# A change to a kernel

A Trainium2 kernel in Tile. Each change is traced through the code before it is run; then its result is given, and at the end why.

## The inputs

From the reference program:

~~~python
kernel_name = 'mk_macaron_d2_jaxref_r8_3ea459'
~~~

The reference program's inputs, by name, type and shape:

~~~text
L0_attn_hidden_states: float32 [4, 512, 256]
L0_attn_Wq: float32 [256, 256]
L0_attn_Wk: float32 [256, 256]
L0_attn_Wv: float32 [256, 256]
L0_attn_Wo: float32 [256, 256]
L0_ffn_wq_gate: int32 [704, 256]
L0_ffn_s_gate: float32 [704]
L0_ffn_wq_up: int32 [704, 256]
L0_ffn_s_up: float32 [704]
L0_ffn_wq_down: int32 [256, 704]
L0_ffn_s_down: float32 [256]
L1_attn_Wq: float32 [256, 256]
L1_attn_Wkv: float32 [256, 128]
L1_attn_Wo: float32 [256, 256]
L1_attn_bo: float32 [256]
L1_ffn_w1: float32 [704, 256]
L1_ffn_w2: float32 [704, 256]
L1_ffn_w3: float32 [256, 704]
~~~

## The kernel

This version passes the check below.

~~~python
from contextlib import ExitStack
import numpy as np
import concourse.bass as bass
import concourse.tile as tile
from concourse import mybir
from concourse.masks import make_identity
from concourse._compat import with_exitstack
F32 = mybir.dt.float32
FR = mybir.dt.float32r
BF = mybir.dt.bfloat16
I32 = mybir.dt.int32
AF = mybir.ActivationFunctionType
ALU = mybir.AluOpType
AX = mybir.AxisListType
PSUM = bass.MemoryType.PSUM
NB = 4
T = 512
NC = 4
D = 256
HID = 704
NMT = 11
EPS_LN = 1e-5
EPS_Q = 1e-8
PLAN = {
    "lnw": 0.048, "dw": 0.02, "va": -3.2452, "w1": (3.5346, 5.1402, 5.179, 5.8036), "la": 9.696, "lo": 16.587,
    "F000": (-4.7797, -3.9955, 0.5991, 0.6131), "F010": (-2.4824, -1.3829, 0.446, 0.02),
    "F020": (-1.3638, -1.0988, 0.2537, 0.02), "F030": (0.0651, 4.5821, 0.553, 0.052),
    "F001": (5.7086, 7.3629, 0.5108, 0.546), "F100": (8.4238, 9.8336, 0.177, -0.008),
    "F011": (10.2798, 11.4356, 0.4612, -0.091), "F110": (12.5985, 13.3474, 0.4119, 0),
    "F021": (13.7131, 15.2214, 0.181, 0.6814), "F120": (16.1663, 17.4558, 0.1237, 0.057),
    "F031": (17.7281, 19.4342, 0.1794, 0.3572), "F130": (20.6779, 21.4536, 0.097, 0.191),
    "F101": (22.2195, 24.7748, 0.25, 0.0563), "F111": (25.133, 28.5272, 0.2253, 0.8704),
    "F121": (30.2389, 31.997, 0.3174, 0.35), "F131": (32.8792, 33.14, 0.45, -0.035),
    "q": (-5.5246, -4.6753, -4.4543, -3.8, -3.9803, -3.4013),
    "q0": (-2.587, -2.298, -2.236, -1.8988, -1.881, -2.3788),
    "q1": (-0.8449, -0.4249, -0.5049, 0.0611, -0.5218, 0.7637), "fill0": -1.2442, "fill": 0.044,
    "p1": (0.0032, 1.0032), "p10": (-1.1381, -0.5831), "p11": (-0.4778, -0.4629), "p2": (-0.017, 0.963),
    "post": (4.1284, 4.1912), "f2": 0.0459,
}
NEG = -1e30
AFTER = mybir.DependencyInfo(mybir.DependencyClass.Sync, mybir.DependencyReason.DATA)
FLOOR = -3e38
NMM, NSC, NOV = 3, 4, 1
NP, NTMP, NRT, NH, NH5 = 6, 4, 4, 5, 1
VS = 17
@with_exitstack
def macaron(ctx, tc, x, gu0, wd0, s0, sd0, wa0, wq1, wkv1, wo1, bo1, gu1, wd1,
            cs, krow, qrow, out):
    nc = tc.nc
    V, S, G, PE, SY = nc.vector, nc.scalar, nc.gpsimd, nc.tensor, nc.sync
    con = ctx.enter_context(tc.tile_pool(name="con", bufs=1))
    wrk = ctx.enter_context(tc.tile_pool(name="wrk", bufs=2))
    drp = ctx.enter_context(tc.tile_pool(name="drp", bufs=2, space=bass.MemoryType.DRAM))
    pmm = ctx.enter_context(tc.tile_pool(name="pmm", bufs=NMM, space=PSUM))
    psc = ctx.enter_context(tc.tile_pool(name="psc", bufs=NSC, space=PSUM))
    pov = ctx.enter_context(tc.tile_pool(name="pov", bufs=NOV, space=PSUM))
    X = [con.tile([128, NC, D], F32, name=f"X{b}") for b in range(NB)]
    def load_x(b):
        for c2 in range(2) if b == 0 else ():
            SY.dma_start(X[b][:, 2 * c2:2 * c2 + 2], x[b, 256 * c2:256 * c2 + 256].rearrange("(c p) d -> p c d", p=128))
        if b:
            SY.dma_start(X[b], x[b].rearrange("(c p) d -> p c d", p=128))
    load_x(0)
    wtile = con.tile([128, T], BF, name="wtile")
    V.memset(wtile, 0.0)
    warm = con.tile([128, 1], F32, name="warm")
    G.memset(warm, 0.0)
    S.activation(warm, warm, AF.Silu)
    ident = con.tile([128, 128], F32, name="ident")
    make_identity(nc, ident)
    identb = con.tile([128, 128], BF, name="identb")
    V.tensor_copy(identb, ident)
    mask = con.tile([128, T], BF, name="mask")
    G.memset(mask, 0.0)
    G.affine_select(mask[:, T - 128:T], mask[:, T - 128:T], pattern=[[-1, 128]], compare_op=ALU.is_ge,
                    fill=NEG, base=0, channel_multiplier=1)
    maskT = con.tile([128, 128], BF, name="maskT")
    G.memset(maskT, 0.0)
    G.affine_select(maskT, maskT, pattern=[[1, 128]], compare_op=ALU.is_ge, fill=NEG,
                    base=0, channel_multiplier=-1)
    pw = con.tile([128, NC], F32, name="pw")
    G.memset(pw, -0.5)
    pw_ = pov.tile([128, T], F32, tag="o", name="pwarm")
    for i in range(16):
        PE.matmul(pw_, wtile[:, 0:128], wtile, start=True, stop=True)
    GU = [con.tile([128, 2, 2, HID], FR, name=f"GU{i}") for i in range(2)]
    WD = [con.tile([128, 6, D], FR, name=f"WD{i}") for i in range(2)]
    s0t = con.tile([128, 12], F32, name="s0t")
    sgh = con.tile([128, 6], F32, name="sgh")
    sgu = con.tile([128, 6], F32, name="sgu")
    su2 = con.tile([128, 6], F32, name="su2")
    sdt = con.tile([128, D], F32, name="sdt")
    H2 = HID // 2
    def shift(i, dst, w):
        if i:
            S.activation(dst, w, AF.Copy, bias=-128.0)
        else:
            V.tensor_scalar(dst, w, -128.0, None, ALU.add)
    def load_ffn0():
        for h in range(2):
            for k in range(2):
                for i in range(2):
                    w = wrk.tile([128, T], I32, tag=("hh", "hl")[i], name=f"gus{k}{i}{h}", bufs=NH)[:, 0:H2]
                    (SY if i else S).dma_start(w, gu0[:, k, i, h * H2:h * H2 + H2])
                    shift(i, GU[0][:, k, i, h * H2:h * H2 + H2], w)
        SY.dma_start(s0t, s0)
        SY.dma_start(sdt, sd0.rearrange("(o d) -> o d", o=1).to_broadcast([128, D]))
        V.tensor_scalar(sgh, s0t[:, 0:6], 0.5, None, ALU.mult)
        V.tensor_scalar(su2, s0t[:, 6:12], 2.0, None, ALU.mult)
        V.tensor_tensor(sgu, s0t[:, 0:6], s0t[:, 6:12], ALU.mult)
        G.tensor_scalar(sdt, sdt, 0.25, None, ALU.mult)
        for k in range(3):
            w = wrk.tile([128, 2, D], I32, tag="P", name=f"wds{k}", bufs=NP)
            SY.dma_start(w, wd0[:, 2 * k:2 * k + 2])
            shift(0, WD[0][:, 2 * k:2 * k + 2], w)
    ab = con.tile([128, 12], F32, name="absum")
    sm = con.tile([128, 4], F32, name="abs3")
    thr = con.tile([128, 6], F32, name="thr")
    def ffn1_pieces():
        for i in range(2):
            for k in range(2):
                for h in range(2):
                    yield i, gu1[:, k, i, h * H2:h * H2 + H2], GU[1][:, k, i, h * H2:h * H2 + H2]
        for j in range(3):
            yield 2, wd1[:, 2 * j:2 * j + 2], WD[1][:, 2 * j:2 * j + 2]
    def piece(src, nm):
        n = int(np.prod(src.shape[1:]))
        w = wrk.tile([128, T], F32, tag="tmp", name=nm, bufs=NTMP)[:, 0:n]
        if len(src.shape) == 3:
            w = w.rearrange("p (k d) -> p k d", d=D)
        SY.dma_start(w, src)
        return w
    def load_ffn1():
        def sums(n, i, src):
            def f():
                if n == 0:
                    G.memset(ab, 0.0)
                w = piece(src, f"ws{n}")
                for k, v in enumerate([w] if n < 10 else [w[:, 0], w[0:64, 1]]):
                    S.activation(v, v, AF.Abs, accum_out=ab[0:v.shape[0], n + k:n + k + 1])
            return f
        def level():
            V.tensor_reduce(sm[:, 0:2], ab[:, 0:8].rearrange("p (i n) -> p i n", i=2), AX.X, ALU.add)
            V.tensor_reduce(sm[:, 2:3], ab[:, 8:12], AX.X, ALU.add)
            pg = pmm.tile([128, 512], F32, tag="mm", name="pgam")
            ones = wrk.tile([128, T], F32, tag="tmp", name="ones", bufs=NTMP)[:, 0:128]
            G.memset(ones, 1.0)
            PE.matmul(pg[:, 0:3], ones, sm[:, 0:3], start=True, stop=True)
            V.tensor_scalar(thr[:, 0:3], pg[:, 0:3], 1.0 / (HID * D), EPS_Q, ALU.mult, ALU.add)
            V.tensor_scalar(thr[:, 3:6], thr[:, 0:3], -0.5, None, ALU.mult)
            V.tensor_scalar(thr[:, 0:3], thr[:, 0:3], 0.5, None, ALU.mult)
        def quant(n, i, src, dst):
            def f():
                w = piece(src, f"wq{n}")
                G.tensor_scalar(dst, w, thr[:, 3 + i:4 + i], None, ALU.is_lt)
                V.scalar_tensor_tensor(dst, w, thr[:, i:i + 1], dst.bitcast(F32), ALU.is_gt, ALU.subtract)
            return f
        ps = list(ffn1_pieces())
        return ([sums(n, i, s) for n, (i, s, d) in enumerate(ps)] + [level] +
                [quant(n, i, s, d) for n, (i, s, d) in enumerate(ps)])
    def split(dst, src):
        S.copy(dst[0], src)
        G.tensor_tensor(dst[1], src, dst[0].bitcast(F32), ALU.subtract)
    cst = con.tile([128, 2, T], F32, name="cst")
    bot = con.tile([128, D], F32, name="bot")
    WA = {}
    ws0 = []
    def fetch_attn0(hs):
        if 0 in hs:
            SY.dma_start(cst, cs)
        for h in hs:
            w = wrk.tile([128, 2, D], F32, tag="P", name=f"wa0s{h}", bufs=NP)
            SY.dma_start(w, wa0[:, h])
            ws0.append(w)
    def load_attn0():
        WA[0] = []
        for h in range(4):
            if h == 3:
                fetch_attn0((3,))
            w = ws0[h]
            d = con.tile([128, 2, 2, D], FR, tag=f"wa{h}", name=f"wa0{h}", bufs=1)
            split([d[:, i] for i in range(2)], w)
            WA[0].append(d)
    def load_attn1(hs):
        if not WA.get(1):
            WA[1] = [None] * 4
            SY.dma_start(bot, bo1.rearrange("(o d) -> o d", o=1).to_broadcast([128, D]))
        for h in hs:
            src, n = ((wq1, D), (wkv1, 128), None, (wo1, D))[h]
            w = piece(src, f"w1s{h}") if n == D else wrk.tile([128, T], F32, tag="tmp", name=f"w1s{h}", bufs=NTMP)
            if n != D:
                w = w[:, 0:2 * n].rearrange("p (k d) -> p k d", d=n)
                SY.dma_start(w, src)
            d = con.tile([128, 2, 2, n], FR, tag=f"wa{h}", name=f"wa1{h}", bufs=1)
            split([d[:, i] for i in range(2)], w)
            WA[1][h] = d
    Qs = [con.tile([128, 4, T], BF, name=f"Qs{i}") for i in range(4)]
    Ks = [con.tile([128, 4, T], BF, name=f"Ks{i}") for i in range(4)]
    VA = [con.tile([128, NC, 16 * VS + 16], F32, name=f"VA{i}") for i in range(2)]
    def va_pads():
        for v in VA:
            G.memset(v, 0.0)
            G.memset(v[:, :, 0:16 * VS].rearrange("p c (h e) -> p c h e", e=VS)[:, :, :, 16:17], 1.0)
    def layernorm(b, tag, xt, nb, first=False, halves=False):
        o = {}
        xn = [None] * NC
        def stats(c0, n):
            mv = wrk.tile([128, NC, 2], F32, tag="mv", name=f"mv{tag}{c0}")[:, 0:n]
            rs = o["rs"] = wrk.tile([128, NC], F32, tag="rs", name=f"rs{tag}{c0}")[:, 0:n]
            for i in range(n):
                bs = wrk.tile([128, 6], F32, tag="bs", name=f"bs{tag}{c0 + i}", bufs=4)
                V.bn_stats(bs, X[b][:, c0 + i])
                V.bn_aggr(mv[:, i], bs)
            V.tensor_scalar(rs, mv[:, :, 1], EPS_LN, None, ALU.add)
            mr = o["mr"] = wrk.tile([128, NC], F32, tag="mr", name=f"mr{tag}{c0}")[:, 0:n]
            if not first:
                V.tensor_scalar(mr, mv[:, :, 0], -1.0, None, ALU.mult)
            G.tensor_tensor(rs, rs, pw[:, 0:n], ALU.pow)
            if not first:
                G.tensor_tensor(mr, mr, rs, ALU.mult)
            o["mv"] = mv
        def half(c2):
            def f():
                cs2 = range(2 * c2, 2 * c2 + 2)
                if c2 == 0:
                    o["h"] = wrk.tile([128, 2, T], FR, tag=xt + "h", name=f"xh{tag}", bufs=nb)
                    o["l"] = wrk.tile([128, 2, T], FR, tag=xt + "l", name=f"xl{tag}", bufs=nb)
                if first or halves:
                    stats(2 * c2, 2)
                elif c2 == 0:
                    stats(0, NC)
                mv, rs, mr = o["mv"], o["rs"], o["mr"]
                for c in cs2:
                    i = c % 2 if first or halves else c
                    xn[c] = wrk.tile([128, D], F32, tag="xn", name=f"xn{tag}{c}", bufs=4)
                    if first:
                        V.tensor_scalar(xn[c], X[b][:, c], mv[:, i, 0:1], rs[:, i:i + 1], ALU.subtract, ALU.mult)
                    else:
                        S.activation(xn[c], X[b][:, c], AF.Identity, bias=mr[:, i:i + 1], scale=rs[:, i:i + 1])
                p = pmm.tile([128, 2, D], F32, tag="mm", name=f"lt{tag}{c2}")
                for k in range(2):
                    for c in cs2:
                        PE.transpose(p[:, k, c % 2 * 128:c % 2 * 128 + 128], xn[c][:, k * 128:(k + 1) * 128], ident)
                xh = o["h"][:, :, 256 * c2:256 * c2 + 256]
                S.copy(xh, p)
                V.tensor_tensor(o["l"][:, :, 256 * c2:256 * c2 + 256], p, xh.bitcast(F32), ALU.subtract)
            return f
        return [half(0), half(1)], o
    def ffn(L, b, tag, last=False, big=False, first=False):
        th, xo = layernorm(b, tag, "xf", 1, first)
        ho = {}
        def mtile(m):
            if big:
                p = psc.tile([128, T], F32, tag="s", name=f"p{tag}_{m}")
            else:
                p = pmm.tile([128, T], F32, tag="mm", name=f"p{tag}_{m}")
            n = 0
            for xx in (xo["h"], xo["l"]):
                for k in range(2):
                    w = GU[L][:, k].rearrange("p i h -> p (i h)")
                    PE.matmul(p, w[:, m:m + 128], xx[:, k], start=n == 0, stop=n == 3)
                    n += 1
            return p
        def act(i):
            def f():
                if i < 5:
                    hh = ho["h", i] = wrk.tile([128, T], FR, tag="hh", name=f"hh{tag}{i}", bufs=NH)
                    hl = ho["l", i] = wrk.tile([128, T], FR, tag="hl", name=f"hl{tag}{i}", bufs=NH)
                else:
                    h5 = ho["h", 5] = wrk.tile([128, T], FR, tag="h5", name=f"h5{tag}", bufs=NH5)
                if i < 5:
                    pg = mtile(128 * i)
                    pu = mtile(768 + 128 * i)
                    r = 128
                    g, u = pg, pu
                else:
                    p = mtile(640)
                    r = 64
                    g, u = p[0:64], p[64:128]
                t = wrk.tile([128, T], F32, tag="tmp", name=f"t{tag}_{i}", bufs=NTMP)[0:r]
                h = wrk.tile([128, T], F32, tag="tmp", name=f"h{tag}_{i}", bufs=NTMP)[0:r]
                if L == 0 and big:
                    S.activation(t, g, AF.Silu, scale=s0t[0:r, i:i + 1])
                    V.scalar_tensor_tensor(h, t, su2[0:r, i:i + 1], u, ALU.mult, ALU.mult)
                elif L == 0:
                    S.activation(t, g, AF.Tanh, scale=sgh[0:r, i:i + 1])
                    V.scalar_tensor_tensor(t, t, 1.0, g, ALU.add, ALU.mult)
                    if i < 5:
                        S.activation(h, u, AF.Copy, scale=sgu[:, i:i + 1])
                        G.tensor_tensor(h, t, h, ALU.mult)
                    else:
                        V.scalar_tensor_tensor(h, t, sgu[0:r, i:i + 1], u, ALU.mult, ALU.mult)
                else:
                    S.activation(t, g, AF.Tanh, scale=0.5)
                    V.scalar_tensor_tensor(h, t, 1.0, u, ALU.add, ALU.mult)
                if i < 5:
                    S.copy(hh, h)
                    (V if big and i % 2 or (first or last and big) and i > 2 else G).tensor_tensor(hl, h, hh.bitcast(F32), ALU.subtract)
                else:
                    S.copy(h5[0:64], h)
                    V.tensor_tensor(h5[64:128], h, h5[0:64].bitcast(F32), ALU.subtract)
            return f
        def down(c2):
            def f():
                p = pmm.tile([128, 2, D], F32, tag="mm", name=f"d{tag}_{c2}")
                for cc in range(2):
                    c = 2 * c2 + cc
                    ts = slice(c * 128, (c + 1) * 128)
                    lst = [("h", 5)] + [("h", i) for i in range(5)] + [("l", i) for i in range(5)]
                    for n, (l, i) in enumerate(lst):
                        PE.matmul(p[:, cc], ho[l, i][:, ts], WD[L][:, i], start=n == 0, stop=n == 10)
                xv = X[b][:, 2 * c2:2 * c2 + 2]
                if L == 0:
                    t = wrk.tile([128, 2, D], F32, tag="tmp", name=f"dt{tag}_{c2}", bufs=NTMP)
                    V.tensor_tensor(t, p, sdt.unsqueeze(1).to_broadcast([128, 2, D]), ALU.mult)
                    (V if first else G).tensor_tensor(xv, xv, t, ALU.add)
                else:
                    V.scalar_tensor_tensor(xv, p, 0.25, xv, ALU.mult, ALU.add)
                if last:
                    SY.dma_start(out[b, 256 * c2:256 * c2 + 256].rearrange("(c p) d -> p c d", p=128), xv)
            return f
        return th, [act(i) for i in ((0, 1, 2, 5, 3, 4) if first else (5, 0, 1, 2, 3, 4))], [down(0), down(1)]
    def attn(L, b, tag):
        quick = L == 0 and b == 0
        th, xo = layernorm(b, tag, "xa", 1, halves=quick)
        va = VA[b % 2]
        mr = 96 if L == 0 else 105
        def W(j):
            return [WA[L][j][:, i] for i in range(2)]
        def proj(j, m0, M, nm):
            w = W(j)
            p = pmm.tile([128, T], F32, tag="mm", name=nm)
            n = 0
            for i, xx in ((0, xo["h"]), (1, xo["h"]), (0, xo["l"])):
                for k in range(2):
                    PE.matmul(p[0:M], w[i][:, k, m0:m0 + M], xx[:, k], start=n == 0, stop=n == 5)
                    n += 1
            return p[0:M]
        def tmp(nm):
            return wrk.tile([128, T], F32, tag="rt", name=nm + tag, bufs=NRT)
        def parts(src, dr, nm, own=False, up=False, fast=False):
            M = src.shape[0]
            h, m, l = (2, 1, 0) if up else (0, 1, 2)
            pt = wrk.tile([128, 3, T], BF, tag="tb", name=nm + tag, bufs=2)[128 - M:128]
            r = src if own else tmp(nm + "r")[0:M]
            S.copy(pt[:, h], src)
            V.tensor_tensor(r, src, pt[:, h], ALU.subtract)
            S.copy(pt[:, m], r)
            (V if fast else G).tensor_tensor(pt[:, l], r, pt[:, m], ALU.subtract)
            SY.dma_start(dr.rearrange("i d h t -> (d h) i t"), pt)
        def fill(dst, dr, h0, which):
            ds = dr.rearrange("i d h t -> d i h t")[:, :, h0:h0 + 4]
            for r, q, k in ((0, 0, (1, 3)), (32, (1, 3), 2), (64, (0, 2), (0, 2))):
                i = q if which == "q" else k
                src = ds[:, i[0]:i[1]] if isinstance(i, tuple) else ds[:, i:i + 1].to_broadcast([16, 2, 4, T])
                SY.dma_start(dst[r:r + 32], src)
        def dram(nh, nm):
            return drp.tile([3, 16, nh, T], BF, tag=f"dr{nm}{nh}", name=f"dr{nm}{tag}")
        drs = {}
        def fills(g):
            def f():
                if b == 0:
                    kconst(g)
                fill(Qs[g], drs["q"], 4 * g, "q")
                if L == 0:
                    fill(Ks[g], drs["k"], 4 * g, "k")
                elif g == 0:
                    fill(Ks[b % 2], drs["k"], 0, "k")
            return f
        def rope(j, which):
            def f():
                pa = proj(j, 0, 128, f"pa{which}{tag}")
                pb = proj(j, 128, 128, f"pb{which}{tag}")
                t1, t2, t3, t4 = [tmp(f"r{which}{i}") for i in range(4)]
                cos, sin = cst[:, 0], cst[:, 1]
                V.tensor_tensor(t1, pa, cos, ALU.mult)
                V.tensor_tensor(t4, pa, sin, ALU.mult)
                V.tensor_tensor(t2, pb, sin, ALU.mult)
                V.tensor_tensor(t3, pb, cos, ALU.mult)
                G.tensor_tensor(t1, t1, t2, ALU.subtract)
                (V if quick else G).tensor_tensor(t3, t3, t4, ALU.add)
                dr = dram(16, which)
                parts(t1, dr[:, 0:8], f"ra{which}", True, which == "k")
                parts(t3, dr[:, 8:16], f"rc{which}", True, which == "k", quick)
                drs[which] = dr
            return f
        def q1():
            dr = dram(16, "q")
            for j in range(2):
                parts(proj(0, j * 128, 128, f"pq{j}{tag}"), dr[:, 8 * j:8 * j + 8], f"q{j}")
            drs["q"] = dr
        def k1():
            dr = dram(4, "k")
            kv = tmp("kv")
            S.copy(kv, proj(1, 0, 128, f"pk{tag}"))
            parts(kv[64:128], dr, "k", True, True)
            drs["k"] = dr
            p = pmm.tile([128, NC, 64], F32, tag="mm", name=f"pv{tag}")
            for c in range(NC):
                PE.transpose(p[:, c], kv[0:64, c * 128:(c + 1) * 128], ident[0:64, 0:64])
            dv = va[:, :, 0:4 * VS].rearrange("p c (h e) -> p c h e", e=VS)
            S.copy(dv[:, :, :, 0:16], p.rearrange("p c (h e) -> p c h e", e=16))
        def kconst(i):
            if L == 0:
                SY.dma_start(Ks[i][96:98], krow[6:8].unsqueeze(1).to_broadcast([2, 4, T]))
            else:
                if i < 2:
                    SY.dma_start(Ks[i][96:107], krow.unsqueeze(1).to_broadcast([11, 4, T]))
                SY.dma_start(Qs[i][96:105], qrow[:, 4 * i:4 * i + 4])
        def vproj(c2):
            def f():
                p = pmm.tile([128, 2, D], F32, tag="mm", name=f"pv{c2}{tag}")
                for cc in range(2):
                    ts = slice((2 * c2 + cc) * 128, (2 * c2 + cc + 1) * 128)
                    n = 0
                    for i, xx in ((0, xo["h"]), (1, xo["h"]), (0, xo["l"])):
                        for k in range(2):
                            PE.matmul(p[:, cc], xx[:, k, ts], W(2)[i][:, k], start=n == 0, stop=n == 5)
                            n += 1
                dv = va[:, 2 * c2:2 * c2 + 2, 0:16 * VS].rearrange("p c (h e) -> p c h e", e=VS)
                S.copy(dv[:, :, :, 0:16], p.rearrange("p c (h e) -> p c h e", e=16))
            return f
        def kst(g):
            return Ks[g] if L == 0 else Ks[b % 2]
        def pass1(g):
            Q, K = Qs[g], kst(g)
            mo = {}
            def unit(c, hs, N):
                def f():
                    if c == 0:
                        mo[0] = wrk.tile([128, 4, NC], F32, tag="mx", name=f"mx{g}{tag}")
                    mx = mo[0]
                    p = psc.tile([128, T], F32, tag="s", name=f"s1_{g}{c}{hs[0]}{tag}")
                    st = N
                    for i, h in enumerate(hs):
                        PE.matmul(p[:, i * st:i * st + N], Q[0:mr, h, c * 128:(c + 1) * 128],
                                  K[0:mr, h, 0:N], start=True, stop=True)
                    for i, h in enumerate(hs):
                        pi = p[:, i * st:i * st + N]
                        V.tensor_tensor_reduce(pi, pi, mask[:, T - N:T], 1.0, FLOOR, ALU.add, ALU.max,
                                               mx[:, h, c:c + 1])
                return f
            def fin():
                mx = mo[0]
                wide = wtile[:, 128 * g:128 * g + 128]
                mh = wide[:, 0:32].rearrange("p (l h c) -> p l h c", l=2, h=4)
                V.tensor_scalar(mh[:, 0], mx, -1.0, None, ALU.mult)
                V.scalar_tensor_tensor(mh[:, 1], mx, -1.0, mh[:, 0], ALU.mult, ALU.subtract)
                pt = pmm.tile([128, T], BF, tag="mm", name=f"mt{g}{tag}")
                PE.transpose(pt[:, 0:128], wide, identb)
                mt = wrk.tile([32, 128], BF, tag="mt", name=f"mts{g}{tag}")
                V.tensor_copy(mt, pt[0:32, 0:128])
                SY.dma_start(Q[mr:mr + 2], mt)
            us = [unit(0, (0, 1, 2, 3), 128), unit(1, (0, 1), 256), unit(1, (2, 3), 256)]
            us += [unit(c, (h,), 128 * (c + 1)) for c in (2, 3) for h in range(4)]
            return us, fin
        co = {}
        def pass2(g):
            Q, K = Qs[g], kst(g)
            nr = mr + 2
            o = [None]
            def steep(h):
                return L == 1 and g == 0 and h == 0
            pt = {}
            def expo(kc, hs):
                def f():
                    N = T - 128 * kc
                    n = len(hs)
                    P = wrk.tile([128, T], F32, tag="P", name=f"P{g}{kc}{hs[0]}{tag}", bufs=NP)
                    P = P[:, 0:n * N].rearrange("p (h n) -> p h n", h=n)
                    p = psc.tile([128, T], F32, tag="s", name=f"s2_{g}{kc}{hs[0]}{tag}")
                    for i, h in enumerate(hs):
                        PE.matmul(p[:, i * N:i * N + N], K[0:nr, h, kc * 128:(kc + 1) * 128],
                                  Q[0:nr, h, kc * 128:T], start=True, stop=not steep(h))
                        if steep(h):
                            PE.matmul(p[:, i * N:i * N + 128], identb, maskT, start=False, stop=True)
                        pt[kc, h] = P[:, i]
                    pt["last"] = S.activation(P, p[:, 0:n * N].rearrange("p (a n) -> p a n", n=N), AF.Exp, scale=0.25)
                    if not steep(hs[-1]):
                        pt["last"] = G.affine_select(P[:, :, 0:128], P[:, :, 0:128], pattern=[[0, n], [1, 128]],
                                                     compare_op=ALU.is_ge, fill=0.0, base=0, channel_multiplier=-1)
                return f
            def pv(kc):
                def f():
                    if kc == 0:
                        o[0] = pov.tile([128, T], F32, tag="o", name=f"o{g}{tag}")
                    with tc.high_priority(20):
                        for h in range(4):
                            hv = 4 * g + h if L == 0 else h
                            m = PE.matmul(o[0][32 * h:32 * h + 32, kc * 128:T], va[:, kc, hv * VS:hv * VS + 32],
                                          pt[kc, h], start=kc == 0, stop=kc == 3)
                            if kc < 3 and h < 3:
                                tc.add_manual_dep(m.ins if hasattr(m, "ins") else m, (pt["last"].ins if hasattr(pt["last"], "ins") else pt["last"]).name, AFTER, reason="side by side")
                return f
            us = []
            for kc in range(NC):
                n = (1, 1, 2, 4)[kc]
                us += [expo(kc, tuple(range(h, h + n))) for h in range(0, 4, n)] + ([pv(kc)] if kc < 2 else [])
            us += [pv(2), pv(3)]
            ot = [None]
            def evac():
                ot[0] = wrk.tile([128, T], F32, tag="oT", name=f"oT{g}{tag}", bufs=1)
                S.copy(ot[0], o[0])
            def fin():
                if g == 0:
                    co["c"] = wrk.tile([128, NC, D], F32, tag="ctx", name=f"ctx{tag}", bufs=1)
                ctxt, oT = co["c"], ot[0]
                pt = pmm.tile([128, NC, 4, 32], F32, tag="mm", name=f"ot{g}{tag}")
                for c in range(NC):
                    PE.transpose(pt[:, c].rearrange("p i e -> p (i e)"), oT[:, c * 128:(c + 1) * 128], ident)
                ri = wrk.tile([128, NC, 4, 1], F32, tag="ri", name=f"ri{g}{tag}")
                V.reciprocal(ri, pt[:, :, :, 16:17])
                V.tensor_tensor(ctxt[:, :, 64 * g:64 * g + 64].rearrange("p c (i e) -> p c i e", e=16),
                                pt[:, :, :, 0:16], ri.to_broadcast([128, NC, 4, 16]), ALU.mult)
            return us + [evac], fin
        def ctr(k):
            def f():
                if k == 0:
                    co["h"] = wrk.tile([128, 2, T], FR, tag="ch", name=f"ch{tag}", bufs=1)
                    co["l"] = wrk.tile([128, 2, T], FR, tag="cl", name=f"cl{tag}", bufs=1)
                ctxt, ch, cl = co["c"], co["h"], co["l"]
                p = pmm.tile([128, T], F32, tag="mm", name=f"ct{k}{tag}")
                for c in range(NC):
                    PE.transpose(p[:, c * 128:(c + 1) * 128], ctxt[:, c, k * 128:(k + 1) * 128], ident)
                S.copy(ch[:, k], p)
                V.tensor_tensor(cl[:, k], p, ch[:, k].bitcast(F32), ALU.subtract)
            return f
        def oproj(c2):
            def f():
                p = pmm.tile([128, 2, D], F32, tag="mm", name=f"po{c2}{tag}")
                for cc in range(2):
                    ts = slice((2 * c2 + cc) * 128, (2 * c2 + cc + 1) * 128)
                    n = 0
                    for i, xx in ((0, co["h"]), (1, co["h"]), (0, co["l"])):
                        for k in range(2):
                            PE.matmul(p[:, cc], xx[:, k, ts], W(3)[i][:, k], start=n == 0, stop=n == 5)
                            n += 1
                xv = X[b][:, 2 * c2:2 * c2 + 2]
                if L == 1:
                    G.tensor_tensor(xv, xv, bot.unsqueeze(1).to_broadcast([128, 2, D]), ALU.add)
                V.tensor_tensor(xv, xv, p, ALU.add)
            return f
        pre = [list(th), [rope(1, "k"), vproj(0), vproj(1)] if L == 0 else [k1]]
        pre[0] += [rope(0, "q")] if L == 0 else [q1]
        if quick:
            pre = [list(th) + [rope(1, "k")], [rope(0, "q"), vproj(0), vproj(1)]]
        return dict(pre=pre, fills=fills, pass1=pass1, pass2=pass2,
                    post=[ctr(0), ctr(1), oproj(0), oproj(1)])
    load_ffn0()
    load_x(1)
    fetch_attn0((0, 1, 2))
    for b in range(2, NB):
        load_x(b)
    plan = []
    def put(t0, t1, fs):
        for i, f in enumerate(fs):
            plan.append((t0 + (t1 - t0) * i / len(fs), f))
    def ff(L, b, s, big=0):
        key = f"F{L}{b}{s}"
        t0, t1, dl, dd = PLAN[key]
        ln, act, down = ffn(L, b, f"f{L}{s}{b}", last=(L == 1 and s == 1), big=bool(big), first=key == "F000")
        put(t0 - dl, t0 - dl + PLAN["lnw"], ln)
        put(t0, t1, act)
        put(t1 + dd, t1 + dd + PLAN["dw"], down)
    for b in range(NB):
        for L in range(2):
            for s in range(2):
                ff(L, b, s, big=(L, b, s) in ((0, 0, 0), (0, 1, 0), (1, 3, 1)))
    put(PLAN["va"], PLAN["va"], [va_pads, load_attn0])
    at = [attn(n // 4, n % 4, f"a{n // 4}{n % 4}") for n in range(8)]
    w1 = load_ffn1()
    put(PLAN["w1"][0], PLAN["w1"][1], w1[:12])
    put(PLAN["w1"][2], PLAN["w1"][3], w1[12:])
    put(PLAN["la"], PLAN["la"], [lambda: load_attn1((0, 1))])
    put(PLAN["lo"], PLAN["lo"], [lambda: load_attn1((3,))])
    for n in range(8):
        a = at[n]
        q = PLAN[f"q{n}"] if f"q{n}" in PLAN else [4 * n + v for v in PLAN["q"]]
        put(q[0], q[1], a["pre"][0][:2])
        put(q[2], q[3], a["pre"][0][2:])
        put(q[4], q[5], a["pre"][1])
        for g in range(4):
            s = 4 * n + g
            f0 = PLAN["fill0"] + .01 * g if n == 0 else s - 3 + PLAN["fill"]
            put(f0, f0, [a["fills"](g)])
            u, fin = a["pass1"](g)
            o = PLAN[f"p1{s}"] if s < 2 else [s - 2 + v for v in PLAN["p1"]]
            put(o[0], o[1], u + [fin])
            u, fin = a["pass2"](g)
            put(s + PLAN["p2"][0], s + PLAN["p2"][1], u)
            put(s + PLAN["p2"][1] + PLAN["f2"], 0, [fin])
        put(4 * n + PLAN["post"][0], 4 * n + PLAN["post"][1], a["post"])
    plan.sort(key=lambda e: e[0])
    for _, f in plan:
        f()
def _chunks(w, k):
    return np.ascontiguousarray(w.reshape(k, 128, w.shape[1]).transpose(1, 0, 2))
def _gate_up(wg, wu):
    return np.stack([_chunks(wg.T, 2), np.roll(_chunks(wu.T, 2), 64, axis=2)], axis=2)
def _down(wd):
    w = wd.T
    return _chunks(np.concatenate([w, w[640:704]], axis=0), 6)
def _parts(v):
    out = []
    v = v.astype(np.float32).astype(np.float64)
    for _ in range(3):
        m, e = np.frexp(v)
        out.append(np.ldexp(np.rint(m * 256.0) / 256.0, e).astype(np.float32))
        v = v - out[-1]
    return out
def kernel(**inputs):
    import concourse.bacc as _bacc
    from ml_dtypes import bfloat16 as BF16
    from concourse.bass_utils import run_bass_kernel_spmd as _run
    I = {k: np.asarray(v) for k, v in inputs.items()}
    wg, wu, wd = I["L0_ffn_wq_gate"], I["L0_ffn_wq_up"], I["L0_ffn_wq_down"]
    s0 = np.zeros((128, 12), np.float32)
    for i, s in enumerate((I["L0_ffn_s_gate"], I["L0_ffn_s_up"])):
        for m in range(6):
            v = s[128 * m:128 * m + 128]
            s0[:len(v), 6 * i + m] = v
    perm = np.array([h * 16 + e for e in range(16) for h in range(16)])
    kperm = np.array([g * 16 + e for e in range(16) for g in range(4)])
    wa0 = np.stack([
        _chunks(I["L0_attn_Wq"].T[:, perm], 2),
        _chunks(I["L0_attn_Wk"].T[:, perm], 2),
        _chunks(I["L0_attn_Wv"].T, 2),
        _chunks(I["L0_attn_Wo"].T, 2)], axis=1)
    wkv = I["L1_attn_Wkv"]
    wq1, wo1 = _chunks(I["L1_attn_Wq"][:, perm], 2), _chunks(I["L1_attn_Wo"], 2)
    wkv1 = _chunks(np.concatenate([wkv[:, 64:], wkv[:, kperm]], axis=1), 2)
    half = np.arange(0, 16, 2, dtype=np.float32) / np.float32(16)
    inv = (np.float32(1.0) / np.power(np.float32(10000.0), half)).astype(np.float32)
    fr = np.arange(T, dtype=np.float32)[None, :] * inv[:, None]
    cs = np.stack([np.repeat(np.cos(fr), 16, axis=0), np.repeat(np.sin(fr), 16, axis=0)], axis=1).astype(np.float32)
    start = 2.0 ** (-2.0 ** (-(np.log2(16) - 3.0)))
    slopes = np.array([start ** (i + 1) for i in range(16)], np.float32)
    pos = np.arange(T, dtype=np.float32)
    one = np.ones(T, np.float32)
    hi, lo = (pos >= 256).astype(np.float32), pos % 256
    krow = np.stack([hi, hi, hi, lo, lo, lo, one, one, one, one, one])
    s4 = 4.0 * slopes[:, None].astype(np.float64) * np.ones((1, T))
    qrow = np.stack(_parts(256.0 * s4) + _parts(s4) + _parts(-s4 * pos))
    ins = {
        "x": I["L0_attn_hidden_states"],
        "gu0": _gate_up(wg, wu), "wd0": _down(wd), "s0": s0, "sd0": I["L0_ffn_s_down"],
        "wa0": wa0, "wq1": wq1, "wkv1": wkv1, "wo1": wo1, "bo1": I["L1_attn_bo"],
        "gu1": _gate_up(I["L1_ffn_w1"], I["L1_ffn_w2"]), "wd1": _down(I["L1_ffn_w3"]),
        "cs": cs, "krow": krow.astype(BF16), "qrow": qrow.astype(BF16),
    }
    nc = _bacc.Bacc("TRN2", target_bir_lowering=False, num_devices=1)
    arrays, args = {}, []
    for name, a in ins.items():
        a = np.ascontiguousarray(a)
        arrays[f"in_{name}_dram"] = a
        args.append(nc.dram_tensor(f"in_{name}_dram", a.shape, mybir.dt.from_np(a.dtype),
                                   kind="ExternalInput").ap())
    args.append(nc.dram_tensor("out_0_dram", (NB, T, D), F32, kind="ExternalOutput").ap())
    with tile.TileContext(nc, schedule_with_timeline_sim=True) as tc:
        macaron(tc, *args)
    r = _run(nc, [arrays], core_ids=[0])
    return r.results[0]["out_0_dram"]
~~~

## The check

Each version is built for the chip and then run in the instruction-level simulator with its race detector on. The run must end, and the outputs must be finite and agree with the reference within bounds. A version can fail by a data race, a semaphore race, a deadlock, NaN or inf, wrong values, a read of memory that it has not written, or a refusal by the build. The simulator fills memory that was never written with NaN and refuses most reads of bytes that still belong to an earlier tile. Tile gives a tile its slot at its first write; tiles of one tag take their slots in the order in which the code first writes them, while other ready work may be reordered; a deadlock over slots is found when the kernel is built.

## Change 1, to the kernel above

~~~diff
--- before.py
+++ after.py
@@ -22,19 +22,19 @@
 EPS_LN = 1e-5
 EPS_Q = 1e-8
 PLAN = {
-    "lnw": 0.048, "dw": 0.02, "va": -3.2452, "w1": (3.5346, 5.1402, 5.179, 5.8036), "la": 9.696, "lo": 16.587,
-    "F000": (-4.7797, -3.9955, 0.5991, 0.6131), "F010": (-2.4824, -1.3829, 0.446, 0.02),
-    "F020": (-1.3638, -1.0988, 0.2537, 0.02), "F030": (0.0651, 4.5821, 0.553, 0.052),
-    "F001": (5.7086, 7.3629, 0.5108, 0.546), "F100": (8.4238, 9.8336, 0.177, -0.008),
+    "lnw": 0.1645, "dw": 0.02, "va": -3.2452, "w1": (3.4402, 5.0458, 5.0846, 5.7092), "la": 9.696,
+    "lo": 17.2156, "F000": (-4.7797, -3.9955, 0.437, 0.6131), "F010": (-2.4438, -1.5639, 0.446, 0.02),
+    "F020": (-1.3638, -1.0988, 0.2537, 0.3878), "F030": (0.0651, 4.5821, 0.4486, 0.052),
+    "F001": (5.4026, 7.3115, 0.5108, 0.546), "F100": (8.4238, 9.8336, 0.177, 0.1439),
     "F011": (10.2798, 11.4356, 0.4612, -0.091), "F110": (12.5985, 13.3474, 0.4119, 0),
-    "F021": (13.7131, 15.2214, 0.181, 0.6814), "F120": (16.1663, 17.4558, 0.1237, 0.057),
-    "F031": (17.7281, 19.4342, 0.1794, 0.3572), "F130": (20.6779, 21.4536, 0.097, 0.191),
+    "F021": (13.7131, 15.2214, 0.181, 0.6814), "F120": (16.1536, 17.3879, 0.1237, 0.057),
+    "F031": (17.8712, 19.4342, 0.1794, 0.3572), "F130": (20.6779, 21.4536, 0.097, 0.191),
     "F101": (22.2195, 24.7748, 0.25, 0.0563), "F111": (25.133, 28.5272, 0.2253, 0.8704),
-    "F121": (30.2389, 31.997, 0.3174, 0.35), "F131": (32.8792, 33.14, 0.45, -0.035),
-    "q": (-5.5246, -4.6753, -4.4543, -3.8, -3.9803, -3.4013),
+    "F121": (30.2389, 31.997, 0.3174, 0.35), "F131": (32.8792, 33.14, 0.45, 0.01),
+    "q": (-5.5246, -4.6753, -4.4543, -3.6402, -3.9803, -3.4013),
     "q0": (-2.587, -2.298, -2.236, -1.8988, -1.881, -2.3788),
-    "q1": (-0.8449, -0.4249, -0.5049, 0.0611, -0.5218, 0.7637), "fill0": -1.2442, "fill": 0.044,
-    "p1": (0.0032, 1.0032), "p10": (-1.1381, -0.5831), "p11": (-0.4778, -0.4629), "p2": (-0.017, 0.963),
+    "q1": (-0.8225, -0.67, -0.4825, 0.0835, -0.4994, 0.7861), "fill0": -1.2442, "fill": 0.044,
+    "p1": (0.0032, 1.0032), "p10": (-1.1381, -0.5831), "p11": (-0.4453, -0.4304), "p2": (-0.017, 0.963),
     "post": (4.1284, 4.1912), "f2": 0.0459,
 }
 NEG = -1e30
@@ -158,29 +158,32 @@
         ps = list(ffn1_pieces())
         return ([sums(n, i, s) for n, (i, s, d) in enumerate(ps)] + [level] +
                 [quant(n, i, s, d) for n, (i, s, d) in enumerate(ps)])
-    def split(dst, src):
-        S.copy(dst[0], src)
+    def split(dst, src, eng=None):
+        if eng is None:
+            S.copy(dst[0], src)
+        else:
+            eng.tensor_copy(dst[0], src)
         G.tensor_tensor(dst[1], src, dst[0].bitcast(F32), ALU.subtract)
     cst = con.tile([128, 2, T], F32, name="cst")
     bot = con.tile([128, D], F32, name="bot")
     WA = {}
-    ws0 = []
+    ws0 = {}
     def fetch_attn0(hs):
-        if 0 in hs:
-            SY.dma_start(cst, cs)
         for h in hs:
             w = wrk.tile([128, 2, D], F32, tag="P", name=f"wa0s{h}", bufs=NP)
             SY.dma_start(w, wa0[:, h])
-            ws0.append(w)
+            ws0[h] = w
+            if h == 0:
+                SY.dma_start(cst, cs)
     def load_attn0():
-        WA[0] = []
-        for h in range(4):
+        WA[0] = [None] * 4
+        for h in (1, 0, 2, 3):
             if h == 3:
                 fetch_attn0((3,))
             w = ws0[h]
             d = con.tile([128, 2, 2, D], FR, tag=f"wa{h}", name=f"wa0{h}", bufs=1)
-            split([d[:, i] for i in range(2)], w)
-            WA[0].append(d)
+            split([d[:, i] for i in range(2)], w, None if h == 3 else G)
+            WA[0][h] = d
     def load_attn1(hs):
         if not WA.get(1):
             WA[1] = [None] * 4
@@ -247,10 +250,10 @@
             return f
         return [half(0), half(1)], o
     def ffn(L, b, tag, last=False, big=False, first=False):
-        th, xo = layernorm(b, tag, "xf", 1, first)
+        th, xo = layernorm(b, tag, "xf", 1, first, last and big)
         ho = {}
         def mtile(m):
-            if big:
+            if big and not (first or last):
                 p = psc.tile([128, T], F32, tag="s", name=f"p{tag}_{m}")
             else:
                 p = pmm.tile([128, T], F32, tag="mm", name=f"p{tag}_{m}")
@@ -319,7 +322,35 @@
                 if last:
                     SY.dma_start(out[b, 256 * c2:256 * c2 + 256].rearrange("(c p) d -> p c d", p=128), xv)
             return f
-        return th, [act(i) for i in ((0, 1, 2, 5, 3, 4) if first else (5, 0, 1, 2, 3, 4))], [down(0), down(1)]
+        dp = {}
+        def down_tile(i, n):
+            def f():
+                for l in ("h", "l")[:1 + (i < 5)]:
+                    for c in range(NC):
+                        if n == 0 and l == "h":
+                            dp[c] = psc.tile([128, T], F32, tag="s", name=f"d{tag}_{c}")[:, 0:D]
+                        PE.matmul(dp[c], ho[l, i][:, c * 128:c * 128 + 128], WD[L][:, i],
+                                  start=n == 0 and l == "h", stop=n == 5 and (l == "l" or i == 5))
+            return f
+        def down_end(c):
+            def f():
+                xv = X[b][:, c]
+                if L == 0:
+                    t = wrk.tile([128, T], F32, tag="tmp", name=f"dt{tag}_{c}", bufs=NTMP)[:, 0:D]
+                    V.tensor_tensor(t, dp[c], sdt, ALU.mult)
+                    V.tensor_tensor(xv, xv, t, ALU.add)
+                else:
+                    V.scalar_tensor_tensor(xv, dp[c], 0.25, xv, ALU.mult, ALU.add)
+                if last:
+                    SY.dma_start(out[b, 128 * c:128 * c + 128], xv)
+            return f
+        od = (0, 1, 2, 5, 3, 4) if first else (5, 0, 1, 2, 3, 4)
+        if big and (first or last):
+            us = [act(od[0])]
+            for n in range(1, 6):
+                us += [act(od[n]), down_tile(od[n - 1], n - 1)]
+            return th, us, [down_tile(od[5], 5)] + [down_end(c) for c in range(NC)]
+        return th, [act(i) for i in od], [down(0), down(1)]
     def attn(L, b, tag):
         quick = L == 0 and b == 0
         th, xo = layernorm(b, tag, "xa", 1, halves=quick)
@@ -547,8 +578,9 @@
         return dict(pre=pre, fills=fills, pass1=pass1, pass2=pass2,
                     post=[ctr(0), ctr(1), oproj(0), oproj(1)])
     load_ffn0()
+    fetch_attn0((1,))
     load_x(1)
-    fetch_attn0((0, 1, 2))
+    fetch_attn0((0, 2))
     for b in range(2, NB):
         load_x(b)
     plan = []
~~~

### Trace

1. The diff, hunk by hunk.
   - PLAN: new emission times for FFN, attention n=0..1, `w1`, `lo`, `lnw` (0.048 to 0.1645).
   - `split`: optional engine for the high-half copy.
   - `fetch_attn0`/`load_attn0`: `ws0` becomes a dict, weight order 1, 0, 2, 3, `cst` loads after weight 0; tags "P", "wa{h}".
   - `ffn`: passes `last and big` as `halves`; `mtile` uses `pmm` for F000 and F131.
   - New `down_tile`, `down_end`: four `psc` banks `dp[0..3]`, tag "tmp", and output DMAs per 128 rows.
   - Bottom: `fetch_attn0((1,))`, then `load_x(1)`, then `fetch_attn0((0, 2))`.

2. Times versus data. Does any reader of X[b] now precede its writer in the sorted plan?
   - F000: LN at -5.217 and -5.135, acts from -4.780, down at -3.382. Attention 0 LN is at -2.587.
   - F010: LN -2.890, acts -2.444 to a last one at -1.711, down -1.544. Attention 1 LN is at -0.8225.
   - F020: LN -1.618, acts from -1.364, down -0.711. Attention 2 LN is at 2.475.
   - F030: LN -0.384, last act 3.83, down 4.634. Attention 3 LN is at 6.475.
   - F001: LN 4.892, after attention 0's post items (4.128 to below 4.191); down 7.858. F100's LN is at 8.247, its down at 9.978, and attention 4 LN is at 10.475.
   - F021 down is 15.903 and 15.913; F120 LN is 16.030 and its down 17.445; attention 6 LN is 18.475.
   - F031 LN is 17.692, after attention 3's post (16.19). F131 LN is 32.429, after attention 7's post (below 32.191).
   Every chain keeps its direction.

3. The larger `lnw` puts the second LN half 0.082 after the first. Can an act run before that half is emitted? The acts read all T columns of `xo["h"]` and `xo["l"]`. The smallest lead is F130's 0.097, then F120's 0.1237; both exceed 0.082. No act comes early.

4. `rs` and `mr` have two slots and live across both halves when `first` and `halves` are both false. Do two other layernorms fall inside one gap? The steady attention gaps are 2.475 to 2.900, 6.475 to 6.900, 10.475 to 10.900 and so on by 4. FFN LNs fall at 4.892, 8.247, 9.819, 12.187, 13.532, 16.030, 17.692, 20.581, 21.970, 24.908, 29.922 and 32.429, none inside. Two FFN gaps do not overlap either. No slot shortage arises.

5. Slots of one: "xfh" and "xfl", bufs=1. F011's LN at 9.819 follows F100's last act at 9.599. F020's LN at -1.618 follows F010's last at -1.711. F031's at 17.692 follows F120's last at 17.182. For "hh"/"hl" (5 slots) and "h5" (1), the next FFN's acts must follow the previous down:
   - F030 at 0.065 after F020's down at -0.70;
   - F001 at 5.403 after 4.644;
   - F011 at 10.280 after F100's 9.988;
   - F120 at 16.154 after 15.913;
   - F131 at 32.879 after F121's down at 32.347 to 32.357.
   The order never asks for a slot whose last reader is emitted later.

6. Weights. `w1[:12]` runs 3.440 to below 5.046 with `level` last; the quantisers begin at 5.085, so `thr` exists. `GU[1]` and `WD[1]` finish by 5.71, before F100. `lo` at 17.216 overwrites "wa3" after the last layer-0 `oproj` (below 16.19) and before attention 4's (20.1). These close.

7. Loads. "P" has NP=6: wds0..2, then wa0s1, wa0s0, wa0s2 fill six slots. wa0s3 is fetched inside `load_attn0` when h is 3 and reuses wds0's slot, whose only reader is `shift`, emitted already. `ws0[1]`, `ws0[0]`, `ws0[2]` are keys set before -3.245. `cst` loads in the (0, 2) call, well before `rope` at -2.236. `WA[0][h]` is a four-entry list indexed as before; `W(0..3)` sees the right matrix despite the 1, 0, 2, 3 order.

8. `eng.tensor_copy(dst[0], src)` with `G`: both operands are SBUF, [128,2,256], F32 to FR. The Trainium skill's GPSIMD page lists `tensor_copy` and forbids only PSUM. Could the FR rounding differ from ScalarE's? The next line subtracts `dst[0].bitcast(F32)`, so the low half is taken from what was actually stored, and G already writes FR in that function. Is a Pool read-after-write unordered? The partitions are the same, and Tile tracks the dependency on `dst[0]`. It closes, with slight uncertainty about rounding only.

9. New accumulation, F000: od = (0,1,2,5,3,4). The unit list is act0, act1, tile(0,0), act2, tile(1,1), act5, tile(2,2), act3, tile(5,3), act4, tile(3,4), then tile(4,5).
   - Trip n=0: l="h" allocates `dp[0..3]` with start=True; l="l" has start=False.
   - n=3, i=5: range `[:1]`, only "h", so the missing `ho["l",5]` is never read.
   - n=5, i=4: "h" stop False, "l" stop True.
   Total is 11 matmuls per c, as in the old `lst`.
   F131: od = (5,0,1,2,3,4). n=0 has only "h" with start=True; n=5, i=4 ends on "l". Again 11.

10. Do four open groups clear each other's bits? The Trainium skill's PSUM page states that `first_mm` clears the whole 2 KiB bank. Each `dp[c]` is a view `[:, 0:D]` of a full [128,512] F32 tile, so each owns a bank, and `mtile` for these FFNs now takes `pmm`. PSUM holds 3+4+1 = 8 banks, unchanged.

11. Does holding all four "s" slots block an earlier-emitted tile? For F000 they live from about -4.64 to -3.38; the next "s" writer is F010's `mtile` at -2.444. For F131 the last earlier users are `s2` tiles emitted before 31.97 and read by their Exp. An act needs two of the three `pmm` slots, both released in the same act. No cycle appears.

12. `down_end`: layer 0 reads one PSUM operand plus SBUF `sdt` [128,256], then adds into X[b][:, c]. Layer 1 uses `dp[c]` and xv, one PSUM input. The four output DMAs cover rows 0..511 exactly. The scale 0.25 and the Silu path are unchanged. The "tmp" tile is used at once.

13. F131's LN with `halves`: `stats(0,2)` and `stats(2,2)` write two columns, and `i = c % 2` reads columns 0 and 1; `mr` is written because `first` is False. It closes.

14. Attention 1 and pass 1: rope k -0.499, rope q -0.4825, then p11 at -0.445: the same relative order. `xa` reuse at -0.8225 follows attention 0's last read at -1.881.

15. Weighing: the riskiest new access is four accumulations open across the acts. It is closed by `psc.tile([128, T], F32, tag="s")` giving a bank each, with no other "s" tile emitted in the window. The forecast is a pass; the remaining doubt is FR output from the Pool copy and the many moved times.

Verdict before the run: it passes the check (chance of passing: 90 in 100).

### Result

The version passed the check. It also gave the right result on a Trainium2 chip.

## Why change 1 passed

A near version read memory that it had not written, or went out of bounds:

~~~text
RuntimeError: Attempt to read data for psum tensor df000_0_282 (id: 12) accessed memory that's potentially conflicting with
  - df000_0_274 (line 331, id: 8)
~~~

From that version to this one:

~~~diff
--- before.py
+++ after.py
@@ -23,17 +23,17 @@
 EPS_Q = 1e-8
 PLAN = {
-    "lnw": 0.048, "dw": 0.02, "va": -3.2452, "w1": (3.5346, 5.1402, 5.179, 5.8036), "la": 9.696, "lo": 16.587,
-    "F000": (-4.7797, -3.9955, 0.5991, 0.6131), "F010": (-2.4824, -1.3829, 0.446, 0.02),
-    "F020": (-1.3638, -1.0988, 0.2537, 0.02), "F030": (0.0651, 4.5821, 0.553, 0.052),
-    "F001": (5.7086, 7.3629, 0.5108, 0.546), "F100": (8.4238, 9.8336, 0.177, -0.008),
+    "lnw": 0.1645, "dw": 0.02, "va": -3.2452, "w1": (3.4402, 5.0458, 5.0846, 5.7092), "la": 9.696,
+    "lo": 17.2156, "F000": (-4.7797, -3.9955, 0.437, 0.6131), "F010": (-2.4438, -1.5639, 0.446, 0.02),
+    "F020": (-1.3638, -1.0988, 0.2537, 0.3878), "F030": (0.0651, 4.5821, 0.4486, 0.052),
+    "F001": (5.4026, 7.3115, 0.5108, 0.546), "F100": (8.4238, 9.8336, 0.177, 0.1439),
     "F011": (10.2798, 11.4356, 0.4612, -0.091), "F110": (12.5985, 13.3474, 0.4119, 0),
-    "F021": (13.7131, 15.2214, 0.181, 0.6814), "F120": (16.1663, 17.4558, 0.1237, 0.057),
-    "F031": (17.7281, 19.4342, 0.1794, 0.3572), "F130": (20.6779, 21.4536, 0.097, 0.191),
+    "F021": (13.7131, 15.2214, 0.181, 0.6814), "F120": (16.1536, 17.3879, 0.1237, 0.057),
+    "F031": (17.8712, 19.4342, 0.1794, 0.3572), "F130": (20.6779, 21.4536, 0.097, 0.191),
     "F101": (22.2195, 24.7748, 0.25, 0.0563), "F111": (25.133, 28.5272, 0.2253, 0.8704),
-    "F121": (30.2389, 31.997, 0.3174, 0.35), "F131": (32.8792, 33.14, 0.45, -0.035),
-    "q": (-5.5246, -4.6753, -4.4543, -3.8, -3.9803, -3.4013),
+    "F121": (30.2389, 31.997, 0.3174, 0.35), "F131": (32.8792, 33.14, 0.45, 0.01),
+    "q": (-5.5246, -4.6753, -4.4543, -3.6402, -3.9803, -3.4013),
     "q0": (-2.587, -2.298, -2.236, -1.8988, -1.881, -2.3788),
-    "q1": (-0.8449, -0.4249, -0.5049, 0.0611, -0.5218, 0.7637), "fill0": -1.2442, "fill": 0.044,
-    "p1": (0.0032, 1.0032), "p10": (-1.1381, -0.5831), "p11": (-0.4778, -0.4629), "p2": (-0.017, 0.963),
+    "q1": (-0.8225, -0.67, -0.4825, 0.0835, -0.4994, 0.7861), "fill0": -1.2442, "fill": 0.044,
+    "p1": (0.0032, 1.0032), "p10": (-1.1381, -0.5831), "p11": (-0.4453, -0.4304), "p2": (-0.017, 0.963),
     "post": (4.1284, 4.1912), "f2": 0.0459,
 }
@@ -328,5 +328,5 @@
                 for l in ("h", "l")[:1 + (i < 5)]:
                     for c in range(NC):
-                        if n == 0:
+                        if n == 0 and l == "h":
                             dp[c] = psc.tile([128, T], F32, tag="s", name=f"d{tag}_{c}")[:, 0:D]
                         PE.matmul(dp[c], ho[l, i][:, c * 128:c * 128 + 128], WD[L][:, i],
~~~

The weak place is `down_tile`. It keeps four sums open in `psc` from the first hidden tile to the last, and the first unit of F000 (n=0, i=0) makes two trips, "h" and then "l".

`if n == 0 and l == "h":` allocates `dp[c]` once, on the same trip whose matmul has `start=n == 0 and l == "h"`. The "l" trip and n=1..5 then add into that tile. That gives 11 matmuls per `c`, with one start and one stop.

The near version had only `if n == 0:`. Its "l" trip rebound every `dp[c]` to a fresh tile while `start` was False. Its first matmul there would accumulate in bytes that this tile had never started and that still belonged to the "h" tile. The message names that pair for c=0: `df000_0_282` (id 12) against `df000_0_274` (id 8). The ids are four apart, one set of four tiles. F131 starts with i=5, which has no "l" trip, so it could not show this fault.

The deciding rule, that most reads of bytes that still belong to an earlier tile are refused, comes from the check and the message. The PSUM page adds that a start clears a whole bank. Each sum owns a full [128, 512] F32 tile, and `mtile` moves to `pmm` for F000 and F131, so no other group starts in those banks. How the near version would behave on a chip: not run.

The trace in hindsight. The forecast was right. Step 9 decided it: it ran n=0 and recorded that only `l="h"` allocates `dp[0..3]`, with the "l" trip at start=False. Steps 10 and 11 closed bank ownership (3+4+1 = 8) and the time the four slots are held.

The emission times recount, among them -5.217, 9.599, 17.182 and -1.881.

The pass, with a right chip result, settles step 8's doubt about the Pool copy into FR and the doubt about the many moved times.

To carry over. When a matmul accumulation is spread over several calls and an inner high/low loop, check that the tile is allocated on exactly the trip that has `start=True`. An allocation guard wider than the start guard rebinds the sum to an unstarted tile.
